# A change to a kernel

A Trainium2 kernel in raw Bass. Each change is traced through the code before it is run; then its result is given, and at the end why.

## The inputs

The reference program's inputs, by name, type and shape:

~~~text
x: float32 [4, 512, 512]
fside_BxS2xS2_0: float32 [4, 512, 512]
ctx_1024: float32 [4, 512, 256]
L0_ffn_gate_w: float32 [8, 512]
L0_ffn_w1: float32 [8, 512, 2048]
L0_ffn_b1: float32 [8, 2048]
L0_ffn_w2: float32 [8, 2048, 512]
L0_ffn_b2: float32 [8, 512]
~~~

## The kernel

This version passes the check below. Parts that the changes do not touch are left out, as marked.

~~~python
from contextlib import ExitStack
import concourse.bass as bass
from concourse import mybir
ALU = mybir.AluOpType
ACT = mybir.ActivationFunctionType
F32 = mybir.dt.float32
F32R = mybir.dt.float32r
BF16 = mybir.dt.bfloat16
U32 = mybir.dt.uint32
AX = mybir.AxisListType
ds = bass.ds
P = 128
# ... lines 13 to 28 left out
):
    B, T, D = x.shape
    O = gate_up.shape[1]
    I = ctx_w.shape[2]
    E, _, DFF = w1.shape
    TOPK = 2
    TT = T // P
    KD = D // P
    KI = I // P
# ... lines 38 to 53 stand in the diff
            return stack.enter_context(nc.sbuf_tensor(name, shape, dt))
        def sem(name):
            return ctx.enter_context(nc.semaphore(name))
        def each(name):
            return [sem(f"{name}{b}") for b in range(B)]
        slot = [ctx.enter_context(nc.psum_tensor(f"slot{i}", [P, 2, 512], F32)) for i in range(4)]
# ... lines 60 to 70 stand in the diff
        SLOTS = [uses.split() for uses in SLOT_USES]
        ALL_DRAINED = [len(uses) for uses in SLOTS]
        def place(use):
            for i, uses in enumerate(SLOTS):
# ... lines 75 to 82 stand in the diff
        neg_half = sb("neg_half", [P, 4])
        half = sb("half", [P, 4])
        euler = sb("euler", [P, TOPK * NT])
        gwt_hi = sb("gwt_hi", [P, KD, E], F32R)
        gwt_lo = sb("gwt_lo", [P, KD, E], F32R)
# ... lines 88 to 95 left out
        lk = sb("lk", [P, TOPK, NT])
        lmax = sb("lmax", [P, NT])
        lsub = sb("lsub", [P, TOPK, NT])
        lexp = sb("lexp", [P, TOPK, NT])
# ... lines 100 to 116 stand in the diff
        var_e = [batch_sb(f"var_e{c}_", [P, TT]) for c in (1, 2)]
        rstd = [batch_sb(f"rstd{c}_", [P, TT]) for c in (1, 2)]
        nmean = [batch_sb(f"nmean{c}_", [P, TT]) for c in (1, 2)]
        nmr = [batch_sb(f"nmr{c}_", [P, TT]) for c in (1, 2)]
        peak = [batch_sb("peak_x", [P, 2, KD]), batch_sb("peak_a", [P, 2, KI])]
        clip = batch_sb("clip", [P, 2, KD])
        crec = batch_sb("crec", [P, KD])
        ratio = batch_sb("ratio", [P, KD])
        sroot = batch_sb("sroot", [P, KD])
        smooth = batch_sb("smooth", [P, 2, KD])
# ... lines 127 to 149 stand in the diff
        filled = [sem(f"filled{i}") for i in range(4)]
        drained = [sem(f"drained{i}") for i in range(4)]
        dve_link = sem("dve_link")
        pool_link = sem("pool_link")
        gwt_ps, gwt_ready = sem("gwt_ps"), sem("gwt_ready")
        var_ready, rstd_ready, nmr_ready = each("var_ready"), each("rstd_ready"), each("nmr_ready")
        xn_ready, xn2_ready = each("xn_ready"), each("xn2_ready")
        ratio_ready, root_ready, smooth_ready = each("ratio_ready"), each("root_ready"), each("smooth_ready")
        srow_ready, wmul_ready = each("srow_ready"), each("wmul_ready")
# ... lines 159 to 178 stand in the diff
            sp.dma_start(gw_rows, gate_w).then_inc(gw_load, 16)
            def load_x(b):
                sp.dma_start(res[:, b * TT:(b + 1) * TT, :], x_v[b]).then_inc(x_load[b], 16)
            def load_w(b):
                sp.dma_start(wv[b][:, :, :], wt_v[b]).then_inc(w_load[b], 16)
# ... lines 184 to 191 left out
            for b in range(B):
                sp.dma_start(cv[b][:, :, :], cx_v[b]).then_inc(c_load[b], 16)
            sp.wait_ge(top_ready, 1)
# ... lines 195 to 228 stand in the diff
            for j in range(TT):
                sp.wait_ge(y_free, before + (B - 1) * TT + j + 1)
                sp.dma_start(out_v[B - 1, :, j, :], res[:, (B - 1) * TT + j, :]).then_inc(stored, 16)
            sp.wait_ge(stored, 16 * (B - 1 + TT))
        @block.gpsimd
        def _(pool):
            g = nc.gpsimd
            g.memset(ident[:, :], 0.0).then_inc(pool_link, 1)
# ... lines 237 to 321 left out
            add_residual(2, 1)
            add_residual(3, 0)
# ... lines 324 to 332 stand in the diff
            pe.wait_ge(consts_ready, 1)
            pe.wait_ge(gw_load, 16)
            for k in range(KD):
                last = t.transpose(bank[7][:, k * E:(k + 1) * E], gw_rows[:, k * P:(k + 1) * P], ident[0:E, 0:E])
            last.then_inc(gwt_ps, 1)
            pe.wait_ge(gwt_ready, 1)
            def fill(use):
                i, n = place(use)
                if n:
                    pe.wait_ge(drained[i], n)
                return slot[i], filled[i]
            def emptied(use):
                i, n = place(use)
                pe.wait_ge(drained[i], n + 1)
            def raw_weight(b, h):
                pe.wait_ge(w_load[b], 16)
                ps, full = fill(f"w.{b}.{h}")
                for k in range(H):
                    for j in range(OT):
                        at = (H * h + k) * P
                        last = t.transpose(ps[:, k, j * P:(j + 1) * P], wv[b][:, j, at:at + P], ident[:, :])
                last.then_inc(full, 1)
            def raw_context(b):
# ... lines 356 to 360 left out
                last.then_inc(full, 1)
# ... lines 362 to 387 left out
            def rounded_w(b, c, h):
# ... lines 389 to 395 left out
                last.then_inc(full, 1)
            def scale_row(b, c):
# ... lines 398 to 401 left out
                last.then_inc(full, 1)
            def product(b, c, h):
# ... lines 404 to 408 left out
                for j in range(H):
                    at = (H * h + j) * P
                    for k in range(n):
                        last = t.matmul(ps[:, j, :], xq[b][:, k, at:at + P], wq[b][:, k, :],
                                        start=(k == 0), stop=(k == n - 1))
                last.then_inc(full, 1)
            def gated(b):
                ps, full = fill(f"a.{b}")
                for j in range(TT):
                    pe.wait_ge(a_ready[b], j + 1)
                    for k in range(KI):
                        last = t.transpose(ps[:, k, j * P:(j + 1) * P], xv[b][:, j, k * P:(k + 1) * P], ident[:, :])
                last.then_inc(full, 1)
            def normed2(b, h):
                ps, full = fill(f"y.{b}.{h}")
                for j in range(TT):
                    pe.wait_ge(xn2_ready[b], j + 1)
                    for k in range(H):
                        at = (H * h + k) * P
# ... lines 428 to 442 stand in the diff
                ps, full = fill("e")
                t.matmul(ps[:, 0, 0:E], logit_sum[:, 0:1].to_broadcast([E, P]), ident[0:E, 0:E],
                         start=True, stop=True).then_inc(full, 1)
            def logit_columns():
                for i in range(4):
                    pe.wait_ge(drained[i], ALL_DRAINED[i])
                for n in range(NT):
                    last = t.transpose(bank[3][:, n * E:(n + 1) * E],
                                       wsc_row[n // TT][0:E, n % TT * P:(n % TT + 1) * P], ident[0:E, 0:E])
                last.then_inc(logcol_ps, 1)
# ... lines 453 to 541 left out
            normed2(3, 1)
            router(2)
# ... lines 544 to 595 stand in the diff
            def normalise(b, c):
                act.wait_ge(nmr_ready[b], c)
                for j in range(TT):
                    s.activation(xv[b][:, j, :], res[:, b * TT + j, :], ACT.Identity, bias=nmr[c - 1][b][:, j:j + 1],
                                 scale=rstd[c - 1][b][:, j:j + 1]).then_inc(xn_ready[b] if c == 1 else xn2_ready[b], 1)
            sums = [0]
            def summed(ins):
                sums[0] += 1
                ins.then_inc(mom_link, 1)
                act.wait_ge(mom_link, sums[0])
            def moments(b, c):
                act.wait_ge(x_load[b], 16)
                for j in range(TT):
                    ins = s.activation(xv[b][:, j, :], res[:, b * TT + j, :], ACT.Identity,
# ... lines 610 to 612 left out
                for j in range(TT):
                    ins = s.activation(xv[b][:, j, :], res[:, b * TT + j, :], ACT.Square,
                                       bias=nmean[0][b][:, j:j + 1], accum_out=mv[b][:, j, 1:2])
# ... lines 616 to 618 left out
            def drain(use):
                i, n = place(use)
                act.wait_ge(filled[i], n + 1)
                return slot[i], drained[i]
            def keep_smooth_row(b, c):
                n = D if c == 1 else I
                ps, _ = drain(f"r{c}.{b}")
                s.copy(rows[b][:, 0:n], ps[:, 1, 0:n]).then_inc(srow_ready[b], 1)
            def round_x(b, c):
                n = D if c == 1 else I
                act.wait_ge(xscale_ready[b], c)
                for j in range(TT):
                    v = xv[b][:, j, 0:n]
                    s.activation(v, v, ACT.Copy, bias=ROUND, scale=rscale[b][:, 0, j:j + 1]).then_inc(xr_ready[b], 1)
            def integers_x(b, c, h):
                act.wait_ge(wmul_ready[b], OT * c)
                ps, empty = drain(f"xq{c}.{b}.{h}" if c == 1 else f"xq2.{b}")
                s.activation(xq[b][:, H * h:H * h + H, :], ps[:, :, :], ACT.Copy, bias=-ROUND).then_inc(empty, 1)
            def integers_w(b, c, h):
                ps, empty = drain(f"wq{c}.{b}.{h}" if c == 1 else f"wq2.{b}")
                s.activation(wq[b][:, H * h:H * h + H, :], ps[:, :, :], ACT.Copy, bias=-ROUND).then_inc(empty, 1)
            def keep_scale_row(b, c):
                ps, empty = drain(f"s{c}.{b}")
                s.copy(wsc_row[b][:, :], ps[:, 0, :]).then_inc(empty, 1)
            def gate(b, h):
                i, n = place(f"p1.{b}.{h}")
# ... lines 645 to 662 stand in the diff
            moments(1, 1)
            normalise(0, 1)
# ... lines 665 to 713 left out
            integers_x(1, 2, 0)
            gate(3, 1)
# ... lines 716 to 723 stand in the diff
            keep_scale_row(2, 2)
            keep_logits(0)
            round_x(3, 2)
            keep_scale_row(3, 2)
# ... lines 728 to 772 stand in the diff
            chain = [0]
            def link(ins):
                chain[0] += 1
                ins.then_inc(dve_link, 1)
                dve.wait_ge(dve_link, chain[0])
# ... lines 778 to 780 left out
            v.tensor_tensor(gwt_lo[:, :, :], g_ps, gwt_hi[:, :, :].bitcast(F32), ALU.subtract).then_inc(gwt_ready, 1)
            def drain(use):
                i, n = place(use)
                dve.wait_ge(filled[i], n + 1)
                return slot[i], drained[i]
            def emptied(use):
                i, n = place(use)
                dve.wait_ge(drained[i], n + 1)
            def moments(b, c):
# ... lines 790 to 800 left out
                v.tensor_scalar(var_e[c - 1][b][:, :], mv[b][:, :, 1], LN_EPS, None, ALU.add).then_inc(var_ready[b], 1)
# ... lines 802 to 837 left out
            def smooth_x(b, c):
                n = D if c == 1 else I
                dve.wait_ge(srow_ready[b], c)
                ps, empty = drain(f"r{c}.{b}")
                row = ps[:, 0:1, 0:n].to_broadcast([P, TT, n])
                m = xv[b][:, :, 0:n]
                v.tensor_tensor(m, m, row, ALU.mult).then_inc(empty, 1)
# ... lines 845 to 849 left out
            def dequant(b, c, h):
                emptied(f"s{c}.{b}")
                ps, empty = drain(f"p{c}.{b}.{h}")
                dst = xv[b] if c == 1 else wv[b]
                for j in range(H):
                    ins = v.scalar_tensor_tensor(out=dst[:, H * h + j, :], in0=ps[:, j, :],
                                                 scalar=scale[b][:, 0, H * h + j:H * h + j + 1], in1=wsc_row[b][:, :],
# ... lines 857 to 867 stand in the diff
                v.tensor_reduce(logit_sum[:, :], logit_part[:, :], AX.X, ALU.add).then_inc(sum_ready, 1)
                ps, empty = drain("e")
                v.tensor_copy(sum_row[:, :], ps[:, 0, 0:E]).then_inc(empty, 1)
# ... lines 871 to 873 left out
            def pick_logits():
# ... lines 875 to 880 left out
                for k in range(TOPK):
                    link(v.tensor_tensor(picked[:, :, :], cols,
                                         onehot[:, k:k + 1, :].to_broadcast([P, NT, E]), ALU.mult))
                    link(v.tensor_reduce(lk[:, k, :], picked[:, :, :], AX.X, ALU.add))
# ... lines 885 to 897 stand in the diff
            amax_w(1, 0)
# ... lines 899 to 972 left out
            keep_lo(2, 1)
# ... lines 974 to 1030 stand in the diff
def kernel(**inputs):
    import numpy as np
# ... lines 1033 to 1036 left out
    for name in _INS:
        a = np.ascontiguousarray(inputs[name])
        arrays[f"in_{name}"] = a
        args.append(nc.dram_tensor(f"in_{name}", a.shape, mybir.dt.from_np(a.dtype), kind="ExternalInput").ap())
    args.append(nc.dram_tensor("out_x", _OUT, F32, kind="ExternalOutput").ap())
# ... lines 1042 to 1044 left out
~~~

## The check

Each version is built for the chip and then run in the instruction-level simulator with its race detector on. The run must end, and the outputs must be finite and agree with the reference within bounds. A version can fail by a data race, a semaphore race, a deadlock, NaN or inf, wrong values, a read of memory that it has not written, or a refusal by the build. The simulator fills memory that was never written with NaN and refuses most reads of bytes that still belong to an earlier tile.

## Change 1, to the kernel above

~~~diff
--- before.py
+++ after.py
@@ -38,16 +38,17 @@
     OT = O // P
     H = KD // 2
     NT = B * TT
-    FT = 4
-    GROUPS = DFF // (FT * P)
-    PAIRS = TOPK * GROUPS // 2
+    FW = 2 * P
+    EP = DFF // FW
+    PAIRS = TOPK * EP
+    NU = PAIRS * 2
     assert O == 2 * I and T == 512 and D == 512 and OT == TT == KD == 4
     x_v = x.rearrange("b (p j) d -> b p j d", j=TT)
     out_v = out.rearrange("b (p j) d -> b p j d", j=TT)
     wt_v = gate_up.rearrange("b (j p) d -> b p j d", p=P)
     cx_v = ctx_w.rearrange("b (j p) i -> b p j i", p=P)
-    w1_v = w1.rearrange("e (k p) (u f) -> e u p k f", p=P, f=P)
-    w2_v = w2.rearrange("e (u f) d -> e u f d", f=P)
+    w1_v = w1.rearrange("e (k p) (u f) -> e u p k f", p=P, f=FW)
+    w2_v = w2.rearrange("e (u r f) d -> e u f r d", r=2, f=P)
     b1_v = b1.rearrange("e (u f) -> e u f", f=P)
     with ExitStack() as ctx:
         def sb(name, shape, dt=F32, stack=ctx):
@@ -60,11 +61,11 @@
         bank = [slot[i // 2][:, i % 2, :] for i in range(8)]
         SLOT_USES = (
             ("w.3.0 c.1 x.2.1 p1.0.1 wq1.1.0 x.3.1 a.0 r1.3 p1.2.1 s1.3 wq1.3.0 xq1.3.1 p1.3.0 wq2.1 c.3 a.3 xq2.2 "
-             "r2.3 s2.3 wq2.3 p2.3.0 y.1.1 y.2.1 r.2 "),
+             "r2.3 s2.3 wq2.3 p2.3.0 y.1.1 y.2.1 r.2 e "),
             ("w.2.0 w.3.1 x.2.0 xq1.0.0 wq1.0.0 x.3.0 wq1.1.1 xq1.2.0 xq1.2.1 wq1.2.1 c.2 wq1.3.1 xq2.1 p2.1.0 "
-             "y.0.0 wq2.2 r.0 p2.2.1 p2.3.1 y.1.0 y.2.0 "),
+             "y.0.0 wq2.2 r.0 p2.2.1 p2.3.1 y.1.0 y.2.0 r.3 "),
             ("w.0.1 w.1.0 x.0.1 x.1.1 w.2.1 s1.0 r1.1 xq1.1.0 xq1.1.1 s1.1 p1.1.0 wq1.2.0 s1.2 p1.2.0 xq2.0 s2.0 "
-             "p2.0.0 a.2 s2.1 p2.1.1 xq2.3 r.1 y.3.1 r.3 e "),
+             "p2.0.0 a.2 s2.1 p2.1.1 xq2.3 r.1 y.3.1 "),
             ("w.0.0 w.1.1 x.0.0 x.1.0 r1.0 c.0 xq1.0.1 wq1.0.1 p1.0.0 r1.2 p1.1.1 r2.0 xq1.3.0 a.1 wq2.0 r2.1 "
              "p2.0.1 p1.3.1 r2.2 y.0.1 s2.2 p2.2.0 y.3.0 "),
         )
@@ -75,8 +76,11 @@
                 if use in uses:
                     return i, uses.index(use)
         res = sb("res", [P, NT, D])
-        xt_hi = sb("xt_hi", [P, KD, B * T], F32R)
-        xt_lo = sb("xt_lo", [P, KD, B * T], F32R)
+        N_OP = 14
+        B11H, B11L, B21H, B21L, B22H, B22L, T1H, T1L, T3H, T3L, T2H, T2L, T4L, T4H = range(N_OP)
+        HI_AT = ((B11H, B21H), (T1L, B22H))
+        LO_AT = ((B11L, B21L), (T3L, B22L))
+        FULL_AT = ((T2H, T4H), (T1H, T3H))
         ident = sb("ident", [P, P])
         ones = sb("ones", [P, P])
         iota8 = sb("iota8", [P, E])
@@ -100,17 +104,18 @@
         lden = sb("lden", [P, NT])
         lrec = sb("lrec", [P, NT])
         rw = sb("rw", [P, PAIRS, NT])
-        b1_rows = sb("b1_rows", [TOPK * GROUPS * FT, P])
+        b1_rows = sb("b1_rows", [NU, P])
         gelu_warm = sb("gelu_warm", [P, 1])
-        b1_col = sb("b1_col", [P, TOPK * GROUPS * FT])
+        b1_col = sb("b1_col", [P, NU])
+        b1_now = sb("b1_now", [P, 2])
         early = ExitStack()
         def batch_sb(name, shape, dt=F32):
             return [sb(f"{name}{b}", shape, dt, early) for b in range(B)]
+        xf = [sb(f"xf{tp}", [P, N_OP, H * T], F32, early) for tp in range(2)]
+        def part(tp, i, n=1):
+            return xf[tp][:, i:i + n, :].rearrange("p o t -> p (o t)")
         wv = batch_sb("wv", [P, OT, D])
         cv = batch_sb("cv", [P, OT, I])
-        xq = batch_sb("xq", [P, KD, T], BF16)
-        xv = batch_sb("xv", [P, TT, D])
-        wq = batch_sb("wq", [P, KD, O], BF16)
         wsc_row = batch_sb("wsc_row", [P, O])
         stats = batch_sb("stats", [P, TT, 6])
         mv = batch_sb("mv", [P, TT, 2])
@@ -127,23 +132,38 @@
         rmax = batch_sb("rmax", [P, 2, TT])
         scale = batch_sb("scale", [P, 2, TT])
         rscale = batch_sb("rscale", [P, 2, TT])
-        rows = [xq[b][:, :, :].bitcast(F32).rearrange("p k t -> p (k t)") for b in range(B)]
         gw_rows = wsc_row[0][0:E, :]
+        XV_AT = ((B11H, 2), (B21H, 2), (B22H, 2), (T2L, 2))
+        XQ_AT = (T2H, T1H, T3H, T2L)
+        WQ_AT = (T4H, T1L, T3L, T4L)
+        xv = [part(1, i, n).rearrange("p (j d) -> p j d", j=TT) for i, n in XV_AT]
+        rows = [part(0, i) for i in XQ_AT]
+        xq = [part(0, i).bitcast(BF16).rearrange("p (k t) -> p k t", k=KD) for i in XQ_AT]
+        wq = [part(0, i).bitcast(BF16).rearrange("p (k o) -> p k o", k=KD) for i in WQ_AT]
         early.close()
-        raw1 = sb("raw1", [P, FT, KD, P])
-        raw2 = sb("raw2", [P, FT, D])
-        w1_hi, w1_lo, w2_hi, w2_lo = [], [], [], []
-        def weight_set(h):
-            w1_hi.append(sb(f"w1_hi{h}", [P, FT, KD, P], F32R))
-            w1_lo.append(sb(f"w1_lo{h}", [P, FT, KD, P], F32R))
-            w2_hi.append(sb(f"w2_hi{h}", [P, FT, D], F32R))
-            w2_lo.append(sb(f"w2_lo{h}", [P, FT, D], F32R))
-        weight_set(0)
-        hid = [sb(f"hid{h}", [P, T]) for h in range(2)]
-        h_hi = [sb(f"h_hi{h}", [P, T], F32R) for h in range(2)]
-        h_lo = [sb(f"h_lo{h}", [P, T], F32R) for h in range(2)]
+        xo = [sb(f"xo{tp}", [P, N_OP, H, T], F32R) for tp in range(2)]
+        raw1 = sb("raw1", [P, KD, FW])
+        raw2 = sb("raw2", [P, 2, D])
+        ssum = sb("ssum", [P, 4, H, P])
+        a_hi = sb("a_hi", [P, 7, H, P], F32R)
+        a_lo = sb("a_lo", [P, 7, H, P], F32R)
+        w2_hi = sb("w2_hi", [P, 2, D], F32R)
+        w2_lo = sb("w2_lo", [P, 2, D], F32R)
         b2_row = sb("b2_row", [P, TOPK, D])
-        weight_set(1)
+        h_hi = sb("h_hi", [P, 4, T], F32R)
+        h_lo = sb("h_lo", [P, 4, T], F32R)
+        e1 = sb("e1", [P, T])
+        e2 = sb("e2", [P, T])
+        e3 = sb("e3", [P, T])
+        hid11 = sb("hid11", [P, T])
+        hid = (hid11, e3, e1, e2)
+        def block_a(f, h):
+            return raw1[:, H * h:H * h + H, f * P:f * P + P]
+        A11, A12, A21, A22 = block_a(0, 0), block_a(0, 1), block_a(1, 0), block_a(1, 1)
+        S1, S2, S3, S4 = (ssum[:, i, :, :] for i in range(4))
+        A_OF = (A11, S2, A12, S3, S1, A22, S4)
+        T_ORDER = (1, 3, 4, 5)
+        B_OF = ((B11H, B11L), (T2H, T2L), (B21H, B21L), (T3H, T3L), (T1H, T1L), (T4H, T4L), (B22H, B22L))
         consts_ready = sem("consts_ready")
         x_load, w_load, c_load, gw_load = each("x_load"), each("w_load"), each("c_load"), sem("gw_load")
         mom_link = sem("mom_link")
@@ -159,20 +179,24 @@
         xscale_ready, wscale_ready = each("xscale_ready"), each("wscale_ready")
         xr_ready, wr_ready = each("xr_ready"), each("wr_ready")
         silu_ready, a_ready, res_added = each("silu_ready"), each("a_ready"), each("res_added")
-        hi_ready = each("hi_ready")
+        lo_ready = each("lo_ready")
+        tsum_ready = [sem(f"tsum_ready{tp}") for tp in range(2)]
+        thi_ready = [sem(f"thi_ready{tp}") for tp in range(2)]
+        t_ready = [sem(f"t_ready{tp}") for tp in range(2)]
         sum_ready, top_ready = sem("sum_ready"), sem("top_ready")
         logcol_ps, lsub_ready, lexp_ready = sem("logcol_ps"), sem("lsub_ready"), sem("lexp_ready")
-        raw1_load = [sem(f"raw1_load{s}") for s in range(FT)]
-        raw2_load = [sem(f"raw2_load{s}") for s in range(FT)]
+        raw1_load, raw2_load = sem("raw1_load"), sem("raw2_load")
         b1_load, b2_load = sem("b1_load"), sem("b2_load")
         b1_ps, b1_ready = sem("b1_ps"), sem("b1_ready")
-        raw_in = sem("raw_in")
-        w_hi_ready, w_ready = sem("w_hi_ready"), sem("w_ready")
-        up_ready, hid_ready, h_ready = sem("up_ready"), sem("hid_ready"), sem("h_ready")
+        raw1_in, raw2_in = sem("raw1_in"), sem("raw2_in")
+        sums_ready, a_hi_ready, a_ops_ready = sem("sums_ready"), sem("a_hi_ready"), sem("a_ops_ready")
+        w2_hi_ready, w2_ready, w2_free = sem("w2_hi_ready"), sem("w2_ready"), sem("w2_free")
+        prod_done, e1_ready, comb_ready = sem("prod_done"), sem("e1_ready"), sem("comb_ready")
+        hid_ready, h_ready = sem("hid_ready"), sem("h_ready")
         y_ready, y_free = sem("y_ready"), sem("y_free")
         stored = sem("stored")
-        up_bank, y_bank = bank[0:2], bank[4:8]
-        STEPS = FT * B
+        x_bank, p_bank, w_bank, y_bank = bank[0], bank[1], bank[2], bank[4:8]
+        b1_bank = bank[3][:, 2 * P:2 * P + NU]
         block = ctx.enter_context(nc.Block())
         @block.sync
         def _(sp):
@@ -195,34 +219,30 @@
             def value_of(k):
                 return sp.value_load(top_i[0:1, k:k + 1], min_val=0, max_val=E - 1)
             expert = [value_of(0)]
-            def load_unit(e, u, s):
-                sp.dma_start(raw1[:, s, :, :], w1_v[ds(e, 1), ds(u, 1)].rearrange("e u p k f -> (e u p) k f")
-                             ).then_inc(raw1_load[s], 16)
-                sp.dma_start(raw2[:, s, :], w2_v[ds(e, 1), ds(u, 1)].rearrange("e u f d -> (e u f) d")
-                             ).then_inc(raw2_load[s], 16)
-            for s in range(FT):
-                load_unit(expert[0], s, s)
-                if s == 1:
-                    expert.append(value_of(1))
-                    for k in range(TOPK):
-                        sp.dma_start(b1_rows[k * GROUPS * FT:(k + 1) * GROUPS * FT, :],
-                                     b1_v[ds(expert[k], 1)].rearrange("e u f -> (e u) f")).then_inc(b1_load, 16)
+            def load_w1(p):
+                sp.dma_start(raw1[:, :, :], w1_v[ds(expert[p // EP], 1), p % EP].rearrange("e p k f -> (e p) k f")
+                             ).then_inc(raw1_load, 16)
+            def load_w2(p):
+                sp.dma_start(raw2[:, :, :], w2_v[ds(expert[p // EP], 1), p % EP].rearrange("e f r d -> (e f) r d")
+                             ).then_inc(raw2_load, 16)
+            load_w1(0)
+            load_w2(0)
+            expert.append(value_of(1))
+            for k in range(TOPK):
+                sp.dma_start(b1_rows[2 * k * EP:2 * (k + 1) * EP, :],
+                             b1_v[ds(expert[k], 1)].rearrange("e u f -> (e u) f")).then_inc(b1_load, 16)
             for k in range(TOPK):
                 sp.dma_start(b2_row[:, k, :], b2[ds(expert[k], 1), :].to_broadcast([P, D])).then_inc(b2_load, 16)
-            for s in range(FT):
-                sp.wait_ge(raw1_load[s], 16)
-                sp.sem_inc(raw_in, 1)
-                sp.wait_ge(raw2_load[s], 16)
-                sp.sem_inc(raw_in, 1)
-            for g in range(1, TOPK * GROUPS):
-                for s in range(FT):
-                    sp.wait_ge(w_ready, 2 * ((g - 1) * FT + s) + 2)
-                    load_unit(expert[g // GROUPS], (g % GROUPS) * FT + s, s)
-                    sp.wait_ge(raw1_load[s], 16 * (g + 1))
-                    sp.sem_inc(raw_in, 1)
-                    sp.wait_ge(raw2_load[s], 16 * (g + 1))
-                    sp.sem_inc(raw_in, 1)
-            before = TT + (TOPK * GROUPS - 1) * NT
+            for p in range(1, PAIRS):
+                sp.wait_ge(a_ops_ready, 7 * p)
+                load_w1(p)
+                sp.wait_ge(w2_ready, 2 * p)
+                load_w2(p)
+                sp.wait_ge(raw1_load, 16 * (p + 1))
+                sp.sem_inc(raw1_in, 1)
+                sp.wait_ge(raw2_load, 16 * (p + 1))
+                sp.sem_inc(raw2_in, 1)
+            before = TT + (PAIRS - 1) * NT
             for b in range(B - 1):
                 sp.wait_ge(y_free, before + (b + 1) * TT)
                 sp.dma_start(out_v[b], res[:, b * TT:(b + 1) * TT, :]).then_inc(stored, 16)
@@ -324,9 +344,74 @@
             add_residual(3, 1)
             inv_std(2, 2)
             inv_std(3, 2)
+            def kept(b, h):
+                slot_i, n = place(f"y.{b}.{h}")
+                pool.wait_ge(drained[slot_i], n + 1)
+            def operand_sums(tp, router_use):
+                even, odd = 2 * tp, 2 * tp + 1
+                slot_i, n = place(router_use)
+                kept(even, 0)
+                kept(odd, 0)
+                pool.wait_ge(filled[slot_i], n + 1)
+                g.tensor_tensor(part(tp, T1L), part(tp, T1H), part(tp, T2H), ALU.subtract).then_inc(tsum_ready[tp], 1)
+                kept(odd, 1)
+                pool.wait_ge(tsum_ready[tp], 1)
+                g.tensor_tensor(part(tp, T2L), part(tp, T3H), part(tp, T1L), ALU.subtract).then_inc(tsum_ready[tp], 1)
+                g.tensor_tensor(part(tp, T3L), part(tp, T3H), part(tp, T1H), ALU.subtract).then_inc(tsum_ready[tp], 1)
+                kept(even, 1)
+                pool.wait_ge(tsum_ready[tp], 2)
+                g.tensor_tensor(part(tp, T4L), part(tp, T4H), part(tp, T2L), ALU.subtract).then_inc(tsum_ready[tp], 1)
+            operand_sums(0, "r.1")
             pool.wait_ge(lsub_ready, TOPK)
             g.tensor_tensor(lexp[:, :, :].rearrange("p k n -> p (k n)"), euler[:, :],
                             lsub[:, :, :].rearrange("p k n -> p (k n)"), ALU.pow).then_inc(lexp_ready, 1)
+            def hid_lo(p, tp, i):
+                pool.wait_ge(hid_ready, 8 + 8 * (2 * p + tp) + 2 * i + 2)
+                g.tensor_tensor(h_lo[:, i, :], hid[i][:, :], h_hi[:, i, :].bitcast(F32), ALU.subtract
+                                ).then_inc(h_ready, 1)
+            def weight_sums(p):
+                pool.wait_ge(raw1_in, p + 1)
+                g.tensor_tensor(S1, A21, A22, ALU.add).then_inc(sums_ready, 1)
+                pool.wait_ge(sums_ready, 4 * p + 5)
+                g.tensor_tensor(S2, S1, A11, ALU.subtract).then_inc(sums_ready, 1)
+                g.tensor_tensor(S3, A11, A21, ALU.subtract).then_inc(sums_ready, 1)
+                pool.wait_ge(sums_ready, 4 * p + 6)
+                g.tensor_tensor(S4, A12, S2, ALU.subtract).then_inc(sums_ready, 1)
+            def weight_lo(p, i):
+                pool.wait_ge(a_hi_ready, 7 * p + 7 + i + 1)
+                g.tensor_tensor(a_lo[:, i, :, :], A_OF[i], a_hi[:, i, :, :].bitcast(F32), ALU.subtract
+                                ).then_inc(a_ops_ready, 1)
+            def down_lo(p, n, f):
+                pool.wait_ge(w2_hi_ready, 2 * p + 2 + n + 1)
+                g.tensor_tensor(w2_lo[:, f, :], raw2[:, f, :], w2_hi[:, f, :].bitcast(F32), ALU.subtract
+                                ).then_inc(w2_ready, 1)
+            def pair(p, first, final):
+                for i in range(4):
+                    hid_lo(p, 0, i)
+                if first:
+                    operand_sums(1, "r.3")
+                if not final:
+                    weight_sums(p)
+                    weight_lo(p, 0)
+                hid_lo(p, 1, 0)
+                if not final:
+                    weight_lo(p, 1)
+                    weight_lo(p, 2)
+                hid_lo(p, 1, 1)
+                if not final:
+                    weight_lo(p, 3)
+                hid_lo(p, 1, 2)
+                hid_lo(p, 1, 3)
+                if not final:
+                    weight_lo(p, 4)
+                    weight_lo(p, 5)
+                    weight_lo(p, 6)
+                    down_lo(p, 0, 1)
+                    down_lo(p, 1, 0)
+            pair(0, True, False)
+            with pool.Fori(1, PAIRS - 1) as p:
+                pair(p, False, False)
+            pair(PAIRS - 1, False, True)
         @block.tensor
         def _(pe):
             t = nc.tensor
@@ -428,15 +513,16 @@
                         last = t.transpose(ps[:, k, j * P:(j + 1) * P], xv[b][:, j, at:at + P], ident[:, :])
                 last.then_inc(full, 1)
             def router(b):
-                emptied(f"y.{b}.0")
-                emptied(f"y.{b}.1")
                 ps, full = fill(f"r.{b}")
-                at, n = b * T, 0
-                for k in range(KD):
-                    for a, v in ((gwt_hi, xt_hi), (gwt_hi, xt_lo), (gwt_lo, xt_hi)):
-                        last = t.matmul(ps[0:E, 0, :], a[:, k, :], v[:, k, at:at + T],
-                                        start=(n == 0), stop=(n == 3 * KD - 1))
-                        n += 1
+                n = 0
+                for h in range(KD // H):
+                    pe.wait_ge(lo_ready[b], h + 1)
+                    hi, lo = HI_AT[b % 2][h], LO_AT[b % 2][h]
+                    for k in range(H):
+                        for a, v in ((gwt_hi, hi), (gwt_hi, lo), (gwt_lo, hi)):
+                            last = t.matmul(ps[0:E, 0, :], a[:, H * h + k, :], xo[b // 2][:, v, k, :],
+                                            start=(n == 0), stop=(n == 3 * KD - 1))
+                            n += 1
                 last.then_inc(full, 1)
             def expert_sums():
                 pe.wait_ge(sum_ready, 1)
@@ -544,52 +630,65 @@
             router(3)
             expert_sums()
             logit_columns()
-            def up(group, h, f, at):
-                pe.wait_ge(w_ready, 2 * (group * FT + f) + 1)
+            def strassen(p, tp, i, dst, start, first):
+                if tp == 0:
+                    pe.wait_ge(a_ops_ready, 7 * p + i + 1)
+                if first and i in T_ORDER:
+                    pe.wait_ge(t_ready[tp], T_ORDER.index(i) + 1)
+                hi, lo = B_OF[i]
                 n = 0
-                for k in range(KD):
-                    for a, v in ((w1_hi, xt_hi), (w1_hi, xt_lo), (w1_lo, xt_hi)):
-                        last = t.matmul(up_bank[f % 2][:, :], a[h][:, f, k, :], v[:, k, ds(at, T)],
-                                        start=(n == 0), stop=(n == 3 * KD - 1))
+                for k in range(H):
+                    for a, v in ((a_hi, hi), (a_hi, lo), (a_lo, hi)):
+                        last = t.matmul(dst, a[:, i, k, :], xo[tp][:, v, k, :], start=(start and n == 0),
+                                        stop=(n == 3 * H - 1), skip_group_check=True)
                         n += 1
-                last.then_inc(up_ready, 1)
-            def down(group, h, f, b):
-                pe.wait_ge(w_ready, 2 * (group * FT + f) + 2)
-                pe.wait_ge(h_ready, group * STEPS + b * FT + f + 1)
+                last.then_inc(prod_done, 1)
+            def down(p, tp, s, i, f, start):
+                q = 2 * p + tp
+                pe.wait_ge(h_ready, 4 + 4 * q + i + 1)
                 for j in range(TT):
-                    if f == 0:
-                        pe.wait_ge(y_free, group * NT + b * TT + j + 1)
+                    if start:
+                        pe.wait_ge(y_free, 8 * q + TT * s + j + 1)
                     n = 0
                     for a, v in ((h_hi, w2_hi), (h_hi, w2_lo), (h_lo, w2_hi)):
-                        last = t.matmul(y_bank[j][:, :], a[f % 2][:, j * P:(j + 1) * P], v[h][:, f, :],
-                                        start=(f == 0 and n == 0), stop=(f == FT - 1 and n == 2),
+                        last = t.matmul(y_bank[j][:, :], a[:, i, j * P:(j + 1) * P], v[:, f, :],
+                                        start=(start and n == 0), stop=(not start and n == 2),
                                         skip_group_check=True)
                         n += 1
-                    if f == FT - 1:
+                    if not start:
                         last.then_inc(y_ready, 1)
-            def pair_of_groups(p, final):
-                for h in range(2):
-                    group = 2 * p + h
-                    with pe.Fori(0, B - 1) as b:
-                        for f in range(FT):
-                            if f < FT - 1:
-                                up(group, h, f + 1, b * T)
-                            else:
-                                up(group, h, 0, b * T + T)
-                            down(group, h, f, b)
-                    for f in range(FT):
-                        if f < FT - 1:
-                            up(group, h, f + 1, (B - 1) * T)
-                        elif not (final and h):
-                            up(group + 1, 1 - h, 0, 0)
-                        down(group, h, f, B - 1)
-            up(0, 0, 0, 0)
+                return last
+            def pair(p, first, final):
+                for tp in range(2):
+                    q = 2 * p + tp
+                    pe.wait_ge(hid_ready, 8 * q + 2)
+                    strassen(p, tp, 0, x_bank, True, first)
+                    pe.wait_ge(comb_ready, 5 * q + 4)
+                    strassen(p, tp, 1, p_bank, True, first)
+                    pe.wait_ge(e1_ready, q + 1)
+                    strassen(p, tp, 2, x_bank, False, first)
+                    pe.wait_ge(comb_ready, 5 + 5 * q + 1)
+                    strassen(p, tp, 3, p_bank, False, first)
+                    pe.wait_ge(comb_ready, 5 * q + 5)
+                    strassen(p, tp, 4, w_bank, True, first)
+                    pe.wait_ge(comb_ready, 5 + 5 * q + 2)
+                    strassen(p, tp, 5, p_bank, False, first)
+                    pe.wait_ge(comb_ready, 5 + 5 * q + 3)
+                    strassen(p, tp, 6, w_bank, False, first)
+                    if tp == 0:
+                        pe.wait_ge(w2_ready, 2 * p + 2)
+                    down(p, tp, 0, 0, 0, True)
+                    down(p, tp, 0, 2, 1, False)
+                    last = down(p, tp, 1, 1, 1, True)
+                    if tp == 1 and not final:
+                        last.then_inc(w2_free, 1)
+                    down(p, tp, 1, 3, 0, False)
             pe.wait_ge(b1_load, 16 * TOPK)
-            t.transpose(bank[2][:, 0:TOPK * GROUPS * FT], b1_rows[:, :],
-                        ident[0:TOPK * GROUPS * FT, 0:TOPK * GROUPS * FT]).then_inc(b1_ps, 1)
-            with pe.Fori(0, PAIRS - 1) as p:
-                pair_of_groups(p, False)
-            pair_of_groups(PAIRS - 1, True)
+            t.transpose(b1_bank, b1_rows[:, :], ident[0:NU, 0:NU]).then_inc(b1_ps, 1)
+            pair(0, True, False)
+            with pe.Fori(1, PAIRS - 1) as p:
+                pair(p, False, False)
+            pair(PAIRS - 1, False, True)
         @block.scalar
         def _(act):
             s = nc.scalar
@@ -645,18 +744,27 @@
                 act.wait_ge(drained[i], n + 1)
                 for j in range(H * h, H * h + H):
                     s.activation(xv[b][:, j, 0:I], xv[b][:, j, 0:I], ACT.Silu).then_inc(silu_ready[b], 1)
-            def keep_hi(b, h):
-                ps, _ = drain(f"y.{b}.{h}")
-                s.copy(xt_hi[:, H * h:H * h + H, b * T:b * T + T], ps[:, :, :]).then_inc(hi_ready[b], 1)
+            def keep_block(b, h):
+                ps, empty = drain(f"y.{b}.{h}")
+                s.copy(xo[b // 2][:, HI_AT[b % 2][h], :, :], ps[:, :, :])
+                s.copy(part(b // 2, FULL_AT[b % 2][h]), ps[:, :, :].rearrange("p k t -> p (k t)")).then_inc(empty, 1)
+            def operand_hi(tp, at, sums):
+                hi, lo = at
+                act.wait_ge(tsum_ready[tp], sums)
+                s.copy(xo[tp][:, hi, :, :].rearrange("p k t -> p (k t)"), part(tp, lo)).then_inc(thi_ready[tp], 1)
+            def operands_hi(tp):
+                operand_hi(tp, (T2H, T2L), 2)
+                operand_hi(tp, (T3H, T3L), 3)
+                operand_hi(tp, (T1H, T1L), 3)
+                operand_hi(tp, (T4H, T4L), 4)
             def keep_logits(b):
                 ps, empty = drain(f"r.{b}")
                 s.activation(wsc_row[b][0:E, :], ps[0:E, 0, :], ACT.Copy, accum_out=logit_part[:, b:b + 1]
                              ).then_inc(empty, 1)
-            def split_hi(f):
-                act.wait_ge(raw1_load[f], 16)
-                s.copy(w1_hi[0][:, f], raw1[:, f]).then_inc(w_hi_ready, 1)
-                act.wait_ge(raw2_load[f], 16)
-                s.copy(w2_hi[0][:, f], raw2[:, f]).then_inc(w_hi_ready, 1)
+            def weight_hi(i):
+                s.copy(a_hi[:, i, :, :], A_OF[i]).then_inc(a_hi_ready, 1)
+            def down_hi(f):
+                s.copy(w2_hi[:, f, :], raw2[:, f, :]).then_inc(w2_hi_ready, 1)
             act.wait_ge(consts_ready, 1)
             s.preload_act_table(ACT.Silu)
             moments(0, 1)
@@ -716,8 +824,8 @@
             keep_smooth_row(2, 2)
             normalise(0, 2)
             round_x(2, 2)
-            keep_hi(0, 0)
-            keep_hi(0, 1)
+            keep_block(0, 0)
+            keep_block(0, 1)
             integers_x(2, 2, 0)
             integers_w(2, 2, 0)
             keep_smooth_row(3, 2)
@@ -728,45 +836,85 @@
             integers_x(3, 2, 0)
             integers_w(3, 2, 0)
             normalise(1, 2)
-            keep_hi(1, 0)
-            keep_hi(1, 1)
+            keep_block(1, 0)
+            keep_block(1, 1)
             normalise(2, 2)
             normalise(3, 2)
-            keep_hi(2, 0)
-            keep_hi(2, 1)
+            keep_block(2, 0)
+            keep_block(2, 1)
             keep_logits(1)
-            keep_hi(3, 0)
-            keep_hi(3, 1)
+            keep_block(3, 0)
+            keep_block(3, 1)
+            operand_hi(0, (T2H, T2L), 2)
             keep_logits(2)
+            operand_hi(0, (T3H, T3L), 3)
+            operand_hi(0, (T1H, T1L), 3)
+            operand_hi(0, (T4H, T4L), 4)
             keep_logits(3)
-            split_hi(0)
-            for f in range(1, FT):
-                split_hi(f)
             s.activation(gelu_warm[:, :], half[:, 0:1], ACT.Gelu_apprx_tanh)
+            act.wait_ge(raw1_load, 16)
+            weight_hi(0)
+            act.wait_ge(sums_ready, 2)
+            weight_hi(1)
+            weight_hi(2)
+            act.wait_ge(sums_ready, 4)
+            weight_hi(3)
+            weight_hi(4)
+            weight_hi(5)
+            weight_hi(6)
+            act.wait_ge(raw2_load, 16)
+            down_hi(1)
+            down_hi(0)
             act.wait_ge(b1_ps, 1)
-            s.copy(b1_col[:, :], bank[2][:, 0:TOPK * GROUPS * FT]).then_inc(b1_ready, 1)
+            s.copy(b1_col[:, :], b1_bank).then_inc(b1_ready, 1)
             act.wait_ge(b1_ready, 1)
-            def pair_of_groups(p, final):
-                for h in range(2):
-                    group = 2 * p + h
-                    with act.Fori(0, B) as b:
-                        for f in range(FT):
-                            act.wait_ge(up_ready, group * STEPS + b * FT + f + 1)
-                            col = group * FT + f
-                            bias = b1_col[:, ds(col, 1)]
-                            s.activation(hid[f % 2][:, :], up_bank[f % 2][:, :], ACT.Gelu_apprx_tanh,
-                                         bias=bias).then_inc(hid_ready, 1)
-                            s.activation(h_hi[f % 2][:, :], up_bank[f % 2][:, :], ACT.Gelu_apprx_tanh,
-                                         bias=bias).then_inc(hid_ready, 1)
-                            nxt = 1 - h
-                            if f == 2 and not (final and h):
-                                n = (group + 1) * FT + b
-                                act.wait_ge(raw_in, 2 * n + 2)
-                                s.copy(w1_hi[nxt][:, ds(b, 1)], raw1[:, ds(b, 1)]).then_inc(w_hi_ready, 1)
-                                s.copy(w2_hi[nxt][:, ds(b, 1)], raw2[:, ds(b, 1)]).then_inc(w_hi_ready, 1)
-            with act.Fori(0, PAIRS - 1) as p:
-                pair_of_groups(p, False)
-            pair_of_groups(PAIRS - 1, True)
+            def gelu(p, i, f, src):
+                bias = b1_now[:, f:f + 1]
+                s.activation(h_hi[:, i, :], src, ACT.Gelu_apprx_tanh, bias=bias).then_inc(hid_ready, 1)
+                s.activation(hid[i][:, :], src, ACT.Gelu_apprx_tanh, bias=bias).then_inc(hid_ready, 1)
+            def pair(p, first, final):
+                for tp in range(2):
+                    q = 2 * p + tp
+                    refill = tp == 1 and not final
+                    def next_hi(i):
+                        if refill:
+                            act.wait_ge(prod_done, 14 * p + 7 + i + 1)
+                            weight_hi(i)
+                    act.wait_ge(prod_done, 7 * q + 1)
+                    act.wait_ge(h_ready, 4 + 4 * q)
+                    s.copy(e1[:, :], x_bank).then_inc(e1_ready, 1)
+                    if tp == 0:
+                        s.copy(b1_now[:, :], b1_col[:, ds(2 * p, 2)]).then_inc(b1_ready, 1)
+                        act.wait_ge(b1_ready, p + 2)
+                    if refill:
+                        act.wait_ge(sums_ready, 4 * p + 8)
+                    next_hi(0)
+                    act.wait_ge(prod_done, 7 * q + 3)
+                    gelu(p, 0, 0, x_bank)
+                    next_hi(1)
+                    next_hi(2)
+                    act.wait_ge(comb_ready, 5 + 5 * q + 3)
+                    gelu(p, 1, 1, e3[:, :])
+                    next_hi(3)
+                    act.wait_ge(comb_ready, 5 + 5 * q + 4)
+                    gelu(p, 2, 1, e1[:, :])
+                    act.wait_ge(comb_ready, 5 + 5 * q + 5)
+                    gelu(p, 3, 0, e2[:, :])
+                    for i in (4, 5, 6):
+                        next_hi(i)
+                    if first and tp == 0:
+                        operands_hi(1)
+                    if refill:
+                        act.wait_ge(raw2_in, p + 1)
+                        act.wait_ge(w2_free, p + 1)
+                        down_hi(1)
+                        act.wait_ge(y_ready, 16 * p + 16)
+                        down_hi(0)
+            act.sem_inc(hid_ready, 8)
+            pair(0, True, False)
+            with act.Fori(1, PAIRS - 1) as p:
+                pair(p, False, False)
+            pair(PAIRS - 1, False, True)
         @block.vector
         def _(dve):
             v = nc.vector
@@ -857,11 +1005,16 @@
                                                  op0=ALU.mult, op1=ALU.mult)
                 ins.then_inc(empty, 1)
             def keep_lo(b, h):
-                ps, empty = drain(f"y.{b}.{h}")
-                dve.wait_ge(hi_ready[b], h + 1)
-                v.tensor_tensor(xt_lo[:, H * h:H * h + H, b * T:b * T + T], ps[:, :, :],
-                                xt_hi[:, H * h:H * h + H, b * T:b * T + T].bitcast(F32), ALU.subtract
-                                ).then_inc(empty, 1)
+                emptied(f"y.{b}.{h}")
+                tp, p = b // 2, b % 2
+                v.tensor_tensor(xo[tp][:, LO_AT[p][h], :, :].rearrange("p k t -> p (k t)"), part(tp, FULL_AT[p][h]),
+                                part(tp, HI_AT[p][h]), ALU.subtract).then_inc(lo_ready[b], 1)
+            def operands_lo(tp):
+                dve.wait_ge(tsum_ready[tp], 4)
+                for n, (hi, lo) in enumerate(((T2H, T2L), (T3H, T3L), (T1H, T1L), (T4H, T4L))):
+                    dve.wait_ge(thi_ready[tp], n + 1)
+                    whole = xo[tp][:, lo, :, :].rearrange("p k t -> p (k t)")
+                    v.tensor_tensor(whole, part(tp, lo), part(tp, hi), ALU.subtract).then_inc(t_ready[tp], 1)
             def choose_experts():
                 for b in range(B):
                     emptied(f"r.{b}")
@@ -885,13 +1038,27 @@
                 link(v.tensor_tensor(lmax[:, :], lk[:, 0, :], lk[:, 1, :], ALU.max))
                 for k in range(TOPK):
                     v.tensor_tensor(lsub[:, k, :], lk[:, k, :], lmax[:, :], ALU.subtract).then_inc(lsub_ready, 1)
-            def split_lo(f):
-                dve.wait_ge(w_hi_ready, 2 * f + 1)
-                v.tensor_tensor(w1_lo[0][:, f], raw1[:, f], w1_hi[0][:, f].bitcast(F32), ALU.subtract
-                                ).then_inc(w_ready, 1)
-                dve.wait_ge(w_hi_ready, 2 * f + 2)
-                v.tensor_tensor(w2_lo[0][:, f], raw2[:, f], w2_hi[0][:, f].bitcast(F32), ALU.subtract
-                                ).then_inc(w_ready, 1)
+            def weight_lo(i):
+                dve.wait_ge(a_hi_ready, i + 1)
+                v.tensor_tensor(a_lo[:, i, :, :], A_OF[i], a_hi[:, i, :, :].bitcast(F32), ALU.subtract
+                                ).then_inc(a_ops_ready, 1)
+            def weight_sum(n, dst, a, b, op):
+                v.tensor_tensor(dst, a, b, op).then_inc(sums_ready, 1)
+                dve.wait_ge(sums_ready, n)
+            def first_weights():
+                dve.wait_ge(raw1_load, 16)
+                weight_sum(1, S1, A21, A22, ALU.add)
+                weight_sum(2, S2, S1, A11, ALU.subtract)
+                weight_lo(0)
+                weight_sum(3, S3, A11, A21, ALU.subtract)
+                weight_sum(4, S4, A12, S2, ALU.subtract)
+                for i in range(1, 7):
+                    weight_lo(i)
+                dve.wait_ge(raw2_load, 16)
+                for n, f in enumerate((1, 0)):
+                    dve.wait_ge(w2_hi_ready, n + 1)
+                    v.tensor_tensor(w2_lo[:, f, :], raw2[:, f, :], w2_hi[:, f, :].bitcast(F32), ALU.subtract
+                                    ).then_inc(w2_ready, 1)
             dve.sem_inc(y_free, TT)
             amax_w(0, 0)
             amax_w(0, 1)
@@ -974,57 +1141,56 @@
             keep_lo(3, 0)
             keep_lo(3, 1)
             choose_experts()
+            operands_lo(0)
             pick_logits()
-            split_lo(0)
-            for f in range(1, FT):
-                split_lo(f)
+            first_weights()
             dve.wait_ge(lexp_ready, 1)
             link(v.tensor_tensor(lden[:, :], lexp[:, 0, :], lexp[:, 1, :], ALU.add))
             link(v.reciprocal(lrec[:, :], lden[:, :]))
             for p in range(PAIRS):
-                ins = v.tensor_tensor(rw[:, p, :], lexp[:, p * TOPK // PAIRS, :], lrec[:, :], ALU.mult)
+                ins = v.tensor_tensor(rw[:, p, :], lexp[:, p // EP, :], lrec[:, :], ALU.mult)
             link(ins)
-            def pair_of_groups(p, final):
-                for h in range(2):
-                    group = 2 * p + h
-                    last_group = final and h == 1
-                    with dve.Fori(0, B) as b:
-                        for f in range(FT):
-                            step = group * STEPS + b * FT + f
-                            dve.wait_ge(hid_ready, 2 * step + 2)
-                            v.tensor_tensor(h_lo[f % 2][:, :], hid[f % 2][:, :], h_hi[f % 2][:, :].bitcast(F32),
-                                            ALU.subtract).then_inc(h_ready, 1)
-                            nxt = 1 - h
-                            if f == 2 and not last_group:
-                                n = (group + 1) * FT + b
-                                dve.wait_ge(w_hi_ready, 2 * n + 2)
-                                v.tensor_tensor(w1_lo[nxt][:, ds(b, 1)], raw1[:, ds(b, 1)],
-                                                w1_hi[nxt][:, ds(b, 1)].bitcast(F32), ALU.subtract
-                                                ).then_inc(w_ready, 1)
-                                v.tensor_tensor(w2_lo[nxt][:, ds(b, 1)], raw2[:, ds(b, 1)],
-                                                w2_hi[nxt][:, ds(b, 1)].bitcast(F32), ALU.subtract
-                                                ).then_inc(w_ready, 1)
-                            if last_group and f < TOPK:
-                                for j in range(TT):
-                                    k = f
-                                    r = res[:, ds(b * TT + j, 1), :].rearrange("p o d -> p (o d)")
-                                    ins = v.scalar_tensor_tensor(
-                                        out=r, in0=b2_row[:, k, :], scalar=rw[:, k * (PAIRS // TOPK), ds(b * TT + j, 1)],
-                                        in1=r, op0=ALU.mult, op1=ALU.add)
-                                ins.then_inc(dve_link, 1)
-                                dve.wait_ge(dve_link, chain[0] + TOPK * b + f + 1)
+            dve.sem_inc(comb_ready, 5)
+            dve.sem_inc(h_ready, 4)
+            def pair(p, first, final):
+                for tp in range(2):
+                    q = 2 * p + tp
+                    def combine(dst, src, other):
+                        v.tensor_tensor(dst[:, :], src, other[:, :], ALU.add).then_inc(comb_ready, 1)
+                    dve.wait_ge(prod_done, 7 * q + 2)
+                    dve.wait_ge(e1_ready, q + 1)
+                    dve.wait_ge(h_ready, 4 + 4 * q)
+                    combine(e2, p_bank, e1)
+                    dve.wait_ge(prod_done, 7 * q + 4)
+                    combine(e3, p_bank, e1)
+                    dve.wait_ge(prod_done, 7 * q + 5)
+                    dve.wait_ge(comb_ready, 5 + 5 * q + 2)
+                    combine(e3, w_bank, e3)
+                    dve.wait_ge(prod_done, 7 * q + 6)
+                    combine(e1, p_bank, e1)
+                    dve.wait_ge(prod_done, 7 * q + 7)
+                    combine(e2, w_bank, e2)
+                    if tp == 1:
+                        dve.wait_ge(y_free, TT + NT * p + 2 * TT)
+                        for k in range(TOPK):
+                            r = res[:, ds(p, 1), :].rearrange("p o d -> p (o d)")
+                            weight = rw[:, k * EP, ds(p, 1)]
+                            v.scalar_tensor_tensor(out=r, in0=b2_row[:, k, :], scalar=weight, in1=r,
+                                                   op0=ALU.mult, op1=ALU.add).then_inc(dve_link, 1)
+                            dve.wait_ge(dve_link, chain[0] + TOPK * p + k + 1)
+                    for s in range(2):
                         for j in range(TT):
-                            dve.wait_ge(y_ready, group * NT + b * TT + j + 1)
-                            r = res[:, ds(b * TT + j, 1), :].rearrange("p o d -> p (o d)")
-                            ins = v.scalar_tensor_tensor(
-                                out=r, in0=y_bank[j][:, :], scalar=rw[:, p, ds(b * TT + j, 1)] if final else
-                                rw[:, ds(p, 1), ds(b * TT + j, 1)].rearrange("p a b -> p (a b)"),
-                                in1=r, op0=ALU.mult, op1=ALU.add)
-                            ins.then_inc(y_free, 1)
+                            n = (2 * tp + s) * TT + j
+                            dve.wait_ge(y_ready, NT * p + n + 1)
+                            r = res[:, n, :]
+                            v.scalar_tensor_tensor(out=r, in0=y_bank[j][:, :],
+                                                   scalar=rw[:, ds(p, 1), n:n + 1].rearrange("p a b -> p (a b)"),
+                                                   in1=r, op0=ALU.mult, op1=ALU.add).then_inc(y_free, 1)
             dve.wait_ge(b2_load, 16 * TOPK)
-            with dve.Fori(0, PAIRS - 1) as p:
-                pair_of_groups(p, False)
-            pair_of_groups(PAIRS - 1, True)
+            pair(0, True, False)
+            with dve.Fori(1, PAIRS - 1) as p:
+                pair(p, False, False)
+            pair(PAIRS - 1, False, True)
 LINKS = 44
 _INS = ["x", "fside_BxS2xS2_0", "ctx_1024", "L0_ffn_gate_w", "L0_ffn_w1", "L0_ffn_b1", "L0_ffn_w2", "L0_ffn_b2"]
 _OUT = (4, 512, 512)
~~~

### Trace

1. The hunks, in order.
   - Shapes: `FW`, `EP`, `PAIRS`, `NU`, and the w1/w2 views.
   - `SLOT_USES`: `r.3` moves to slot 1, `e` to slot 0.
   - `xt_hi`/`xt_lo` give way to 14-part buffers `xf[tp]` (early) and `xo[tp]` (late, F32R). `xv`, `xq`, `rows` and `wq` become views of `xf`.
   - New post-early buffers: `raw1`, `raw2`, `ssum`, `a_hi/lo`, `w2_hi/lo`, `h_hi/lo`, `e1..e3`, `hid11`.
   - New semaphores, among them `lo_ready`, `tsum_ready[2]`, `thi_ready[2]`, `t_ready[2]`, `prod_done`, `comb_ready`. Banks 0, 1, 2 hold products; `b1_bank` is columns 256 on of bank 3.
   - SP: `load_w1`/`load_w2` per pair.
   - Pool: `operand_sums`, weight sums, low parts.
   - PE: router over `xo`, `strassen`, `down`, `pair`.
   - ACT: `keep_block`, `operand_hi`, `weight_hi`, `gelu`, `pair`.
   - DVE: `keep_lo`, `operands_lo`, `first_weights`, `pair`.

2. Space. One part is 2*512*4 = 4096 bytes, so `xf` and `xo` are each 2*57344 = 114688 bytes. After `early.close()` the others add 63488, together 178176. The old early phase with `xt_hi`/`xt_lo` was 65536 + 122880 = 188416 plus small tensors. The new early phase is 114688 + 57344 plus the same small tensors. The need falls.

3. Algebra. The full blocks sit at B11=T2H, B21=T4H, B12=T1H, B22=T3H. Pool forms T1 = B12-B11, T2 = B22-T1, T3 = B22-B12, T4 = B21-T2. The weights give S1 = A21+A22, S2 = S1-A11, S3 = A11-A21, S4 = A12-S2. Bank 0 ends as P1+P2 = C11. `e3` ends as P1+S2T2+S3T3+S1T1 = C22. `e1` gains A22T4 and is C21; `e2` is C12. `gelu(p, 1, 1, e3)`, `gelu(p, 2, 1, e1)` and `gelu(p, 3, 0, e2)` match those f tiles, and `down` pairs i=0,2 with the even batch and 1,3 with the odd. The values are right.

4. Does `keep_block(1, 1)` overwrite live data in T3H, which is `xq[2]`? Slot 0 lists `p2.3.0` before `y.1.1`, and slot 1 lists `p2.2.1 p2.3.1 y.1.0`. The batch 2 product using slot 1 precedes `y.1.0`. The PE position of `p2.2.0` is among left-out lines, so that half is not settled. For tp 1, `keep_block(2, 0)` writes over `xv[0]`, last read by the `y.0.*` transposes, which slots 1 and 3 place earlier.

5. Is a part overwritten before its last reader? `operand_sums(tp)` overwrites T1L (the B12 high part) only after `pool.wait_ge(filled[slot_i], n + 1)` for the odd router, whose reads are then done. `operand_hi` for T2H waits 2 sums, T3H and T1H wait 3, T4H waits 4; each full block is consumed by then. `operands_lo` waits 4 sums before overwriting T2L in place.

6. Main loop counts, q=0. PE asks `hid_ready` 2 of the initial 8, and `comb_ready` 4 of the initial 5. At q=1 it asks 10 = 8+2 (both gelu reads of bank 0 done) and 9 = 5+4 (the last read of bank 1 done). Bank 2 asks 10 = 5+5. For general q the same offsets hold. `y_free` at q=0, s=1 asks 5+j, met by the first update of bank j after the seed of 4. `y_ready` rises 8 per q, matching `NT * p + n + 1`.

7. Mixed incrementers: `h_ready` gets 4 from DVE, then Pool increments. Pool's first needs a gelu, which follows ACT's `act.wait_ge(h_ready, 4 + 4 * q)`, so DVE's come first. `a_ops_ready`, `sums_ready` and `w2_ready` are handed from DVE to Pool through SP's waits before `raw1_in`/`raw2_in`. No race there.

8. `e1` is rewritten after `h_ready` 4+4q, when Pool has read all four hidden blocks of q-1. `h_hi` is rewritten after `prod_done` 7q+3, and PE's downs of q-1 come earlier; the Trainium skill's TensorE page says matmuls complete in program order. Closed.

9. First pair, the T operands. PE runs `pair(0, True, False)`. In `strassen`, with `first` true and i in `(1, 3, 4, 5)`, it does `pe.wait_ge(t_ready[tp], T_ORDER.index(i) + 1)`. Who increments `t_ready`? Only `operands_lo(tp)` on DVE: `v.tensor_tensor(whole, ...).then_inc(t_ready[tp], 1)`.
   - tp 0: DVE calls `operands_lo(0)` after `choose_experts()`. Its inputs are Pool `operand_sums(0, "r.1")` and the four `operand_hi(0, ...)` on ACT. `t_ready[0]` reaches 4.
   - tp 1: Pool calls `operand_sums(1, "r.3")` in its first pair, and ACT calls `operands_hi(1)` under `if first and tp == 0`. The matching DVE call must be `operands_lo(1)`.

10. Is that call anywhere? The DVE `pair(p, first, final)` body is fully printed: the waits, five `combine` calls, the b2 rows, and the y updates. It never uses `first`. Between `choose_experts()` and `pair(0, True, False)` only `operands_lo(0)`, `pick_logits()`, `first_weights()`, the rw work, two `sem_inc` calls, the definition of `pair` and the `b2_load` wait stand. The left-out DVE lines are untouched by the change, and `operands_lo` and `t_ready` are new with it, so they cannot hold the call. `t_ready[1]` stays 0.

11. Consequence: PE finishes tp 0, runs `strassen(0, 1, 0)` (no T wait as i=0), then at i=1 waits `t_ready[1] >= 1`. `prod_done` stops at 8. DVE, at q=1, waits `prod_done >= 9` before its `combine(e2, ...)`. ACT at q=1 stops at `prod_done >= 10`, Pool at `hid_lo(0, 1, 0)`, and SP on `a_ops_ready` or later counts. Nobody can move, on any schedule.

12. Remaining: `b1_bank` shares bank 3 with the logit columns. PE's b1 transpose waits only `b1_load`, while DVE may still read the columns in `pick_logits`, whose opening lines are left out. The byte ranges differ; a same-bank conflict is possible by timing, not certain. The b2 line indexes `res` by p and so needs PAIRS = 16, i.e. DFF = 2048.

13. Ranking: the missing DVE step for tp 1 stops PE on every schedule; the bank 3 overlap is only possible. The forecast is a hang, with PE waiting on `t_ready[1]`.

Verdict before the run: it deadlocks (chance of passing: 3 in 100).

### Result

The version read memory that it had not written, or went out of bounds.

~~~text
RuntimeError: Attempt to read data for sbuf tensor xf0 (id: 34) accessed memory that's potentially conflicting with
  - xo0 (line 55, 
~~~

## Trying a fix

The message refuses a read of `xf0` on bytes that conflict with `xo0`; it is cut after "line 55". After `early.close()`, `xo` takes the bytes of `xf`. `keep_block` writes the high part with `s.copy(xo[b // 2][:, HI_AT[b % 2][h], :, :], ...)`, but the new `keep_lo` reads it as `part(tp, HI_AT[p][h])`, a view of `xf`. This is likely the first refused read. `operands_lo` repeats the slip: `operand_hi` writes `hi` through `xo`, then `part(tp, hi)` reads it. Both reads must name `xo` with a float32 bitcast, like other low parts; the other printed `part` reads take bytes written through `xf`. Steps 9 to 11 also hold: nothing raises `t_ready[1]`, so `operands_lo(1)` is added after the five combines of the first pair's tp 0.

~~~diff
--- before.py
+++ after.py
@@ -1009,5 +1009,6 @@
                 tp, p = b // 2, b % 2
                 v.tensor_tensor(xo[tp][:, LO_AT[p][h], :, :].rearrange("p k t -> p (k t)"), part(tp, FULL_AT[p][h]),
-                                part(tp, HI_AT[p][h]), ALU.subtract).then_inc(lo_ready[b], 1)
+                                xo[tp][:, HI_AT[p][h], :, :].bitcast(F32).rearrange("p k t -> p (k t)"),
+                                ALU.subtract).then_inc(lo_ready[b], 1)
             def operands_lo(tp):
                 dve.wait_ge(tsum_ready[tp], 4)
@@ -1015,5 +1016,6 @@
                     dve.wait_ge(thi_ready[tp], n + 1)
                     whole = xo[tp][:, lo, :, :].rearrange("p k t -> p (k t)")
-                    v.tensor_tensor(whole, part(tp, lo), part(tp, hi), ALU.subtract).then_inc(t_ready[tp], 1)
+                    high = xo[tp][:, hi, :, :].bitcast(F32).rearrange("p k t -> p (k t)")
+                    v.tensor_tensor(whole, part(tp, lo), high, ALU.subtract).then_inc(t_ready[tp], 1)
             def choose_experts():
                 for b in range(B):
@@ -1171,4 +1173,6 @@
                     dve.wait_ge(prod_done, 7 * q + 7)
                     combine(e2, w_bank, e2)
+                    if first and tp == 0:
+                        operands_lo(1)
                     if tp == 1:
                         dve.wait_ge(y_free, TT + NT * p + 2 * TT)
~~~

Both low-part reads now name the tensor that last wrote their high bytes, and no space is added. `operands_lo(1)` waits for Pool's sums and ACT's copies, which need only the combines already issued, so `t_ready[1]` reaches 4 before PE needs it. The risks are ownership tracked more coarsely than bytes where `xf` and `xo` writes alternate, and the shared bank 3 use of `b1_bank`. A pass is more likely than not. Chance of passing: 77 in 100.

The patched version failed with a data race.

~~~text
PsumBankConflict: PSUM bank conflict (core 0): PE WRITE(slot1) and the earlier DVE READ(slot1) both use PSUM bank 3, partitions 0-31, and nothing orders them: the earlier instruction is DVE instruction #214 and engine PE is only synchronized with DVE instructions through #206. Two engines may not access one 2048-byte PSUM bank within the same 32-partition quadrant at the same time, reads included and whether or not their bytes overlap (here partitions 0-127 on DVE and 0-127 on PE): the bank is one single-ported RAM per partition and the hardware does not arbitrate. On trn2 the NEFF runs to completion and NRT reports TRAINIUM_NC_ERROR_TYPE_PSUM_COLLISION (NRT_EXEC_COMPLETED_WITH_ERR, code 1004), a colliding read can return corrupted data and a colliding Activation or DVE write is mostly dropped; measured for every pairing of a PE write, an Activation read or write and a DVE read or write in one block, clean across quadrants and across banks. Order the two with a semaphore wait, or put them on different banks. (neuron-cc's scheduler fences such pairs, in a pass concourse does not run; 
~~~

### A second try, on top of the first

The first fault is gone: the run no longer refuses `xf0` and now shows the bank 3 overlap that step 12 held possible. The message, cut at its end, names a PE write to `slot1`, bank 3, unordered against DVE read #214; PE is ordered only through #206. `logit_columns` puts the logit columns in `bank[3]`, and `pick_logits` on DVE reads them as `cols`, likely #214. The change moved the b1 transpose from `bank[2]` to `b1_bank` in bank 3, behind `b1_load` alone, so PE can write while DVE still reads. PE needs a wait that follows the last `cols` read. `lsub_ready` supplies it: its first increment comes after both linked `picked` products. Moving the bank would meet `w_bank` or other users, so the wait goes before the transpose.

~~~diff
--- before.py
+++ after.py
@@ -685,4 +685,5 @@
                     down(p, tp, 1, 3, 0, False)
             pe.wait_ge(b1_load, 16 * TOPK)
+            pe.wait_ge(lsub_ready, 1)
             t.transpose(b1_bank, b1_rows[:, :], ident[0:NU, 0:NU]).then_inc(b1_ps, 1)
             pair(0, True, False)
~~~

DVE raises `lsub_ready` without needing anything from PE after `logit_columns`, so no cycle arises, and Pool's wait for TOPK is untouched. Afterwards only ACT reads bank 3, behind `b1_ps`. Recounting banks 0, 1, 2 and 4 to 7 through the pairs finds every refill behind its last reader. The remaining risk is a fault in the main loop, which this run may not have reached. Chance of passing: 84 in 100.

The patched version passed the check.

The run passes: the `lsub_ready` wait cures the bank collision, though it also orders the transpose after the `lmax` work, which does not read bank 3. It was not run on a chip. The added `operands_lo(1)` was never tested alone. That `pick_logits` holds the reported read is a guess at left-out lines.

## Why change 1 failed

Two rules decide the case. The first is the stated check: most reads of bytes that belong to another tile are refused. Before the change, `keep_lo` read `xt_hi[...].bitcast(F32)`, the tensor that `keep_hi` had written.

If `xf` and `xo` start at the same address, as their equal sizes suggest, old and new reads reach identical bytes. The read edits then satisfy the checker without moving data, and a chip would not be harmed by the old reads (not run).

The second is on the Trainium skill's PSUM page: two engines may not use one bank and 32-partition quadrant at once, even at different bytes. Disjoint columns of bank 3 were therefore no protection. Before the change the b1 transpose used `bank[2]`, a half of slot 1, whose last drain `logit_columns` had awaited. Unlike the reads of `xf`, this fault is real on a chip.

The trace in hindsight. Steps 5 and 9 went wrong by omission, and no step traced `keep_lo`, which step 1 only lists. Step 5 asked only whether each part was overwritten before its last reader. Step 9 listed the inputs of `operands_lo(0)` without asking under which name they were last written.

Steps 9 to 11 found a missing call that would hang the kernel once the first pair is reached. Step 13 and the verdict forecast it as the result, but the failing run stops earlier. The patched version has `operands_lo(1)`, so no run shows the hang itself.

Step 12 saw the bank 3 overlap and ranked it as only possible by timing. The race detector asks for an ordering, not for an unlucky schedule, so a missing wait was enough to fail the version.

To carry over. When a change lets a freed buffer and its successor share live bytes, list for each read the name that last wrote those bytes, and check that the read uses that name. When it moves a result to another PSUM bank, list every engine that uses that bank in the same 32-partition quadrant and find the wait that orders each pair of accesses by different engines, whatever the columns.
